# A change to a kernel

A Trainium2 kernel in raw Bass. Each change is traced through the code before it is run; then its result is given, and at the end why.

## The inputs

The reference program's inputs, by name, type and shape:

~~~text
L0_attn_x: float32 [2, 2048, 128]
L0_attn_time_mix_k: float32 [128]
L0_attn_time_mix_v: float32 [128]
L0_attn_time_mix_r: float32 [128]
L0_attn_time_decay: float32 [128]
L0_attn_time_first: float32 [128]
L0_attn_Wk: float32 [128, 128]
L0_attn_Wv: float32 [128, 128]
L0_attn_Wr: float32 [128, 128]
L0_attn_Wo: float32 [128, 128]
L0_attn_ln_w: float32 [128]
L0_attn_ln_b: float32 [128]
L0_ffn_slot_init: float32 [64, 128]
L0_ffn_w1: float32 [256, 64]
L0_ffn_b1: float32 [64]
L0_ffn_w2: float32 [64, 64]
L0_ffn_b2: float32 [64]
L0_ffn_tau: float32 [1]
L0_ffn_Wih: float32 [384, 128]
L0_ffn_Whh: float32 [384, 128]
L0_ffn_bih: float32 [384]
L0_ffn_bhh: float32 [384]
L0_ffn_wq: float32 [128, 32]
L0_ffn_bq: float32 [32]
L0_ffn_wk: float32 [128, 32]
L0_ffn_bk: float32 [32]
L0_ffn_wv: float32 [128, 128]
L0_ffn_bv: float32 [128]
L0_ffn_ln_g: float32 [128]
L0_ffn_ln_b: float32 [128]
L0_ffn_wvp: float32 [128, 128]
L0_ffn_bvp: float32 [128]
L0_ffn_wo: float32 [128, 128]
L0_ffn_bo: float32 [128]
L1_attn_w_rms_mix: float32 [128]
L1_attn_Wg: float32 [128, 128]
L1_attn_bg: float32 [128]
L1_attn_Wv: float32 [128, 128]
L1_attn_bv: float32 [128]
L1_attn_Wd: float32 [128, 128]
L1_attn_bd: float32 [128]
L1_attn_w_rms_attn: float32 [128]
L1_attn_Wqkv: float32 [384, 128]
L1_attn_Wo: float32 [128, 128]
L1_attn_w_rms_ffn: float32 [128]
L1_attn_Wgate: float32 [512, 128]
L1_attn_Wup: float32 [512, 128]
L1_attn_Wout: float32 [128, 512]
L1_ffn_router_ln_scale: float32 [128]
L1_ffn_router_ln_bias: float32 [128]
L1_ffn_router_w: float32 [8, 128]
L1_ffn_router_b: float32 [8]
L1_ffn_expert_ln_scale: float32 [8, 128]
L1_ffn_expert_ln_bias: float32 [8, 128]
L1_ffn_w1: float32 [8, 512, 128]
L1_ffn_b1: float32 [8, 512]
L1_ffn_w2: float32 [8, 128, 512]
L1_ffn_b2: float32 [8, 128]
~~~

## The kernel

This version passes the check below. Parts that the changes do not touch are left out, as marked.

~~~python
from contextlib import ExitStack
import concourse.bass as bass
from concourse import mybir
P = 128
F32 = mybir.dt.float32
BF16 = mybir.dt.bfloat16
U32 = mybir.dt.uint32
ALU = mybir.AluOpType
ACT = mybir.ActivationFunctionType
AX_X = mybir.AxisListType.X
B, T, C = 2, 2048, 128
NTOK = B * T
NT = NTOK // P
TG = 4
GW = TG * P
NG = NT // TG
GB = NG // B
SLOTS = 64
NH, DH, DHP = 16, 8, 9
NPART = 6
QP = (0, 0, 1, 1, 0, 2)
KP = (0, 1, 0, 1, 2, 0)
DFF, NF = 512, 4
E = 8
NEG = -1.0e30
LN_EPS, RMS_EPS, MOE_EPS = 1e-5, 1e-6, 1e-6
HQ = 4
NQ = NH // HQ
R3 = 3
# ... lines 30 to 34 left out
COLS = [("mk", 1), ("mv", 1), ("mr", 1), ("decay", 1), ("first", 1), ("ln_w", 1), ("ln_b", 1), ("bvp", 1),
        ("w_mix", 1), ("bg", 1), ("bv", 1), ("bd", 1), ("w_attn", 1), ("w_ffn", 1), ("rln_s", 1), ("rln_b", 1),
        ("els", 8), ("elb", 8), ("b1", 32)]
ROWS = [("b2", 64), ("tau", 1), ("bih", 384), ("bhh", 384), ("bv", 128), ("ln_g", 128), ("ln_b", 128),
        ("bo", 128), ("router_b", 8), ("iota8", 8)]
def places(pack):
    at, out = 0, {}
    for name, n in pack:
        out[name] = (at, at + n)
        at += n
    return out, at
def build(nc, x, mat0, mat1, mat2, cols, rows, w2s, bqk, b1s, moe_w1, moe_w2, moe_b2, out):
# ... lines 47 to 53 left out
    q_dram = nc.dram_tensor("q_parts", [3, NH, DH, NTOK], BF16, kind="Internal").ap()
    k_dram = nc.dram_tensor("k_parts", [3, NH, DH, NTOK], BF16, kind="Internal").ap()
    with ExitStack() as ctx:
        def sb(name, shape, dt=F32):
            return ctx.enter_context(nc.sbuf_tensor(name, shape, dt))
        def sem(name):
            return ctx.enter_context(nc.semaphore(name))
        M0, M1, M2 = sb("M0", [P, n0]), sb("M1", [P, n1]), sb("M2", [P, n2])
        CO, RO = sb("CO", [P, ncol]), sb("RO", [P, nrow])
        W2S, BQK, B1S = sb("W2S", [64, 64]), sb("BQK", [32, 2]), sb("B1S", [64, 1])
        B2E = sb("B2E", [E, P])
        ACC = sb("ACC", [P, NT, C])
        XN = sb("XN", [P, NT, C + 1])
        BIG = sb("BIG", [P, 4 * NTOK])
        SM = sb("SM", [P, 4096])
        m0 = {k: M0[:, a:b] for k, (a, b) in p0.items()}
        m1 = {k: M1[:, a:b] for k, (a, b) in p1.items()}
        m2 = {k: M2[:, a:b] for k, (a, b) in p2.items()}
        co = {k: CO[:, a:b] for k, (a, b) in pc.items()}
        ro = {k: RO[:, a:b] for k, (a, b) in pr.items()}
        ident = m0["ident"]
        ST = sb("ST", [P, NT, 6])
        MV = sb("MV", [P, NT, 2])
        VE = sb("VE", [P, NT])
        RS = sb("RS", [P, NT])
        MH = sb("MH", [P, NT])
        cst = sb("cst", [P, 16])
        DEC = sb("DEC", [P, GW])
        PS = ctx.enter_context(nc.psum_tensor("PS", [P, 8, 512], F32))
        bank = [PS[:, i, :] for i in range(8)]
        bank4 = [b.rearrange("p (t c) -> p t c", t=TG) for b in bank]
        XH = BIG[:, 0:NTOK].rearrange("p (t c) -> p t c", t=NT)
        XT = BIG[:, NTOK:NTOK + B * (T + 1)].rearrange("p (b t) -> p b t", b=B)
        o = NTOK + B * (T + 1) + 2
        LG = BIG[:, o:o + NT * SLOTS].rearrange("p (t s) -> p t s", t=NT)
        o += NT * SLOTS
        LR = BIG[:, o:o + NT * SLOTS].rearrange("p (t s) -> p t s", t=NT)
        o += NT * SLOTS
        xnT = [BIG[:, o + 512 * i:o + 512 * i + 512] for i in range(2)]
        o += 1024
        R2 = sb("R2", [P, 2048])
        mixed = [[BIG[:, o + 512 * j:o + 512 * j + 512] for j in range(3)], [R2[:, 512 * j:512 * j + 512] for j in range(3)]]
        assert o + 1536 <= 4 * NTOK
        V8 = sb("V8", [P, NT, 8])
# ... lines 98 to 101 left out
        SS = [SM[:, 3072 + 512 * i:3072 + 512 * i + 512] for i in range(2)]
# ... lines 103 to 119 left out
        def meet(eng, k):
            eng.wait_ge(phase_done, k)
        class Steps:
            def __init__(self, eng, s):
                self.eng, self.s, self.n = eng, s, 0
            def __call__(self, ins):
                self.n += 1
                ins.then_inc(self.s, 1)
            def wait(self):
                self.eng.wait_ge(self.s, self.n)
        block = ctx.enter_context(nc.Block())
        def slot_tile(i, n=P):
            return BIG[:, i:i + n]
# ... lines 133 to 143 left out
        SVO = sb("SVO", [SLOTS, B, P])
        XLT = BIG[:, 0:NTOK]
        o = NTOK + B * (T + 1) + 2 + NT * SLOTS
        XR = BIG[:, o:o + NT * P].rearrange("p (t c) -> p t c", t=NT)
        XL = BIG[:, NTOK:2 * NTOK].rearrange("p (t c) -> p t c", t=NT)
# ... lines 149 to 153 left out
        tv_t = [SM[:, 3072 + 512 * i:3584 + 512 * i] for i in range(2)]
        ta_t = [R2[:, 512 * i:512 * i + 512] for i in range(2)]
        hh_t = [R2[:, 1024 + 512 * i:1536 + 512 * i] for i in range(2)]
        alphaT_ready, alphaTs_ready, o_ready, x1_ready = sem("alphaT_ready"), sem("alphaTs_ready"), sem("o_ready"), sem("x1_ready")
        xr2_ready, tr_ready, trs_ready = sem("xr2_ready"), sem("tr_ready"), sem("trs_ready")
        gvd_ready, gate_ready, gvd_used = sem("gvd_ready"), sem("gate_ready"), sem("gvd_used")
        scan_ready, hT_ready, hT_used = sem("scan_ready"), sem("hT_ready"), sem("hT_used")
        xl_ready, xlT_ready, xlTs_ready = sem("xl_ready"), sem("xlT_ready"), sem("xlTs_ready")
        rl_ready, gates_ready = sem("rl_ready"), sem("gates_ready")
        x3T = [SM[:, 512 * i:512 * i + 512] for i in range(2)]
        part = [[SM[:, 1024 + 768 * i + 256 * j:1280 + 768 * i + 256 * j].bitcast(BF16) for j in range(3)] for i in range(2)]
        part2 = [[R2[:, 768 * i + 256 * j:768 * i + 256 * j + 256].bitcast(BF16) for j in range(3)] for i in range(2)]
        rest = [SM[:, 2560 + 512 * i:3072 + 512 * i] for i in range(2)]
        VN = sb("VN", [P, NT, NH, DHP])
        VD = sb("VD", [P, 2, NH, DHP])
        x2_ready = sem("x2_ready")
        x3_ready, x3T_ready, x3Ts_ready = sem("x3_ready"), sem("x3T_ready"), sem("x3Ts_ready")
        qkv_ready, q_split, k_split, v_copied = sem("qkv_ready"), sem("q_split"), sem("k_split"), sem("v_copied")
        q_out, k_out = [sem("q_out0"), sem("q_out1")], [sem("k_out0"), sem("k_out1")]
        o = NTOK
        CW = 2 * P
        QS = [BIG[0:48, o + 2048 * i:o + 2048 * i + 2048].bitcast(BF16).rearrange("p (h t) -> p h t", h=NH) for i in range(2)]
        o += 4096
        KS = [BIG[0:48, o + 3072 * i:o + 3072 * i + 3072].bitcast(BF16).rearrange("p (h t) -> p h t", h=NH) for i in range(2)]
        o += 6144
        assert o <= 4 * NTOK
        SM2 = sb("SM2", [P, (2 + 3 * R3 - 8) * 512])
        tiles4 = [a[:, 512 * i:512 * i + 512].rearrange("p (h k) -> p h k", h=HQ)
                  for a, n in ((SM, 8), (SM2, 3 * R3 - 6)) for i in range(n)]
        D4, P4, PT4, PC4 = tiles4[0:2], tiles4[2:2 + R3], tiles4[2 + R3:2 + 2 * R3], tiles4[2 + 2 * R3:2 + 3 * R3]
        AO = [R2[:, 128 * i:128 * i + 128] for i in range(2)]
        aoT = [R2[:, 256 + 128 * i:384 + 128 * i] for i in range(2)]
        NGT_t = sb("NGT", [P, HQ * P])
        NGT = NGT_t[:, :].rearrange("p (h k) -> p h k", h=HQ)
        zero_col = cst[:, 4:5]
        BLT, G2 = sb("BLT", [P, E]), sb("G2", [P, NT, E])
        NM = sb("NM", [P, 2, HQ])
        RC = sb("RC", [P, NH])
        q_in, k_in = [sem("q_in0"), sem("q_in1")], [sem("k_in0"), sem("k_in1")]
        s_ready, s_used, d_ready, p_ready = sem("s_ready"), sem("s_used"), sem("d_ready"), sem("p_ready")
        pt_ready, pts_ready, pc_ready, pv_ready = sem("pt_ready"), sem("pts_ready"), sem("pc_ready"), sem("pv_ready")
        vd_ready, ao_ready, aoT_ready, aoTs_ready, at_ready, x3_done = sem("vd_ready"), sem("ao_ready"), sem("aoT_ready"), sem("aoTs_ready"), sem("at_ready"), sem("x3_done")
        XF = BIG[:, NTOK:2 * NTOK].rearrange("p (t c) -> p t c", t=NT)
        xfT = [SM[:, 512 * i:512 * i + 512] for i in range(2)]
        th_t = [SM[:, 1024 + 512 * i:1536 + 512 * i] for i in range(2)]
        t1_t = [SM[:, 2048 + 512 * i:2560 + 512 * i] for i in range(2)]
        hf_t = [BIG[:, 2 * NTOK + 2048 * i:2 * NTOK + 2048 * i + 2048] for i in range(2)]
        xf_ready, xfT_ready, xfTs_ready, gu_ready, th_ready, gu_used, ff_ready, ff_used = (
            sem("xf_ready"), sem("xfT_ready"), sem("xfTs_ready"), sem("gu_ready"), sem("th_ready"), sem("gu_used"),
            sem("ff_ready"), sem("ff_used"))
        MW1 = BIG[:, NTOK:2 * NTOK].rearrange("p (e h) -> p e h", e=E)
        MW2 = BIG[:, 2 * NTOK:3 * NTOK].rearrange("p (e f d) -> p e f d", e=E, f=NF)
        HE = [BIG[:, 3 * NTOK + 2048 * i:3 * NTOK + 2048 * i + 2048].rearrange("p (f t) -> p f t", f=NF) for i in range(2)]
        GT = sb("GT", [P, NT, E])
        LE = sb("LE", [P, NT, E])
        B1C = sb("B1C", [P, E * NF])
        BLR = sb("BLR", [P, E])
# ... lines 211 to 216 left out
        def _(sp):
            sp.dma_start(M0[:, :], mat0).then_inc(ld_m0, 16)
            for i in range(4):
                sp.dma_start(ACC[:, 8 * i:8 * i + 8, :], x_v[:, 8 * i:8 * i + 8, :]).then_inc(ld_x[i], 16)
            for dst, src in ((CO, cols), (W2S, w2s), (BQK, bqk), (B1S, b1s), (B2E, moe_b2)):
                sp.dma_start(dst[:, :], src).then_inc(ld_small, 16)
            sp.dma_start(RO[:, :], rows.partition_broadcast(P)).then_inc(ld_small, 16)
            sp.dma_start(M1[:, :], mat1).then_inc(ld_m1, 16)
# ... lines 225 to 235 left out
            for i in range(NT // 2):
                if i >= 2:
                    sp.wait_ge(s_ready, 2 * NQ * (i - 1))
                first = i % (NT // 2 // B) == 0
                for p in range(NPART):
                    sp.dma_start(QS[i % 2][8 * p:8 * p + 8, :, :],
                                 q_dram[QP[p]].rearrange("h d t -> d h t")[:, :, i * CW:(i + 1) * CW]).then_inc(q_in[i % 2], 16)
                    lo = P if first else 0
                    sp.dma_start(KS[i % 2][8 * p:8 * p + 8, :, lo:3 * P],
                                 k_dram[KP[p]].rearrange("h d t -> d h t")[:, :, i * CW - P + lo:(i + 1) * CW]).then_inc(k_in[i % 2], 16)
# ... lines 246 to 253 left out
        def _(pool):
            nc.gpsimd.memset(MH[:, :], -0.5).then_inc(pool_step, 1)
            pool.wait_ge(pool_step, 1)
            def rstd(n):
                pool.wait_ge(var_ready, n)
                nc.gpsimd.tensor_tensor(RS[:, :], VE[:, :], MH[:, :], ALU.pow).then_inc(rstd_ready, 1)
            nc.gpsimd.memset(XT[:, :, 0:1], 0.0).then_inc(fills, 1)
            nc.gpsimd.memset(XN[:, :, C:C + 1], 1.0).then_inc(fills, 1)
            nc.gpsimd.memset(VN[:, :, :, DH:DHP], 1.0).then_inc(fills, 1)
            for n in range(1, 8):
                rstd(n)
            meet(pool, 4)
            for i in range(NT * NQ):
                pool.wait_ge(pts_ready, i + 1)
                if i >= R3:
                    pool.wait_ge(pv_ready, i - R3 + 1)
                nc.gpsimd.tensor_tensor(PC4[i % R3], PT4[i % R3], m2["maskcur"].unsqueeze(1).broadcast_to([P, HQ, P]),
                                        ALU.mult).then_inc(pc_ready, 1)
            rstd(8)
        @block.tensor
        def _(pe):
            mm, tr = nc.tensor.matmul, nc.tensor.transpose
            def transposes(dst, src4, n=P):
                for t in range(TG):
                    last = tr(dst[0:n, t * P:(t + 1) * P], src4[:, t, 0:n], ident)
                return last
            pe.wait_ge(ld_m0, 16)
            pe.wait_ge(col_ready, 2)
            mm(bank[2][0:64, 0:1], m0["w1b"], col_t[:, 3:4], start=True, stop=True).then_inc(pre_mm, 1)
            for g in range(NG + 2):
                if g < NG:
# ... lines 285 to 288 left out
                    if g >= 1:
                        pe.wait_ge(xnTs_ready, g)
                    transposes(bank[1], XN[:, g * TG:(g + 1) * TG, :]).then_inc(xnT_ready, 1)
                if 1 <= g <= NG:
                    i = g - 1
# ... lines 294 to 336 left out
            pe.wait_ge(slot_dve, 2)
            tr(bank[4][:, 0:P], si_t, ident).then_inc(slot_pe, 1)
            pe.wait_ge(slot_act, 1)
            for j in range(2):
# ... lines 341 to 343 left out
            pe.wait_ge(slot_dve, 5)
            tr(bank[4][:, 0:P], sn_t, ident).then_inc(slot_pe, 1)
            pe.wait_ge(slot_act, 4)
            mm(bank[5][0:32, 0:P], m1["wq"], snT_t, start=True, stop=True)
# ... lines 348 to 351 left out
            pe.wait_ge(slot_dve, 8)
            tr(bank[4][:, 0:P], pe_t, ident).then_inc(slot_pe, 1)
            pe.wait_ge(slot_act, 6)
            mm(bank[6][:, P:2 * P], pT_t, vv_t, start=True, stop=True).then_inc(slot_pe, 1)
            pe.wait_ge(slot_dve, 9)
            tr(bank[4][:, 0:P], yy_t, ident).then_inc(slot_pe, 1)
            pe.wait_ge(slot_act, 7)
            mm(bank[5][:, 0:P], m1["wvp"], yT_t, start=True, stop=True).then_inc(slot_pe, 1)
# ... lines 360 to 364 left out
            for g in range(NG + 1):
# ... lines 366 to 369 left out
                if g >= 1:
# ... lines 371 to 374 left out
                    for t in range(TG):
                        last = mm(bank4[1][:, t, :], aT[i % 2][:, t * P:(t + 1) * P], SVO[:, i // GB, :], start=True, stop=True)
                    last.then_inc(o_ready, 1)
            pe.wait_ge(ld_m2, 16)
            for g in range(NG + 3):
# ... lines 380 to 384 left out
                if 1 <= g <= NG:
# ... lines 386 to 389 left out
                    for j, w in enumerate(("Wg", "Wv", "Wd")):
                        last = mm(bank[3 + j], m2[w], xrT[i % 2], start=True, stop=True)
                    last.then_inc(gvd_ready, 1)
                if 2 <= g <= NG + 1:
# ... lines 394 to 397 left out
                    for t in range(TG):
                        last = tr(bank4[6][:, t, :], hh_t[i % 2][:, t * P:(t + 1) * P], ident)
                    last.then_inc(hT_ready, 1)
            for g in range(NG):
# ... lines 402 to 404 left out
                transposes(bank[7], XL[:, g * TG:(g + 1) * TG, :]).then_inc(xlT_ready, 1)
            mm(bank[1][:, 0:E], co["rln_b"].broadcast_to([P, P]), m2["router"], start=True, stop=True)
            pe.wait_ge(col_ready, 4)
            for t in range(NT):
# ... lines 409 to 413 left out
            for g in range(NG + 1):
# ... lines 415 to 419 left out
                if g >= 1:
# ... lines 421 to 426 left out
                    o = 1 + 3 * (i % 2)
                    mm(bank[o], m2["Wqkv"][:, 0:P], x3T[i % 2], start=True, stop=True)
                    mm(bank[o + 1], m2["Wqkv"][:, P:2 * P], x3T[i % 2], start=True, stop=True)
                    for t in range(TG):
                        last = mm(bank4[o + 2][:, t, :], x3T[i % 2][:, t * P:(t + 1) * P], m2["Wqkv"][:, 2 * P:3 * P],
                                  start=True, stop=True)
                    last.then_inc(qkv_ready, 1)
            meet(pe, 4)
            def scores(i):
                c, hq = i // NQ, i % NQ
                r = (c // 2) % 2
                if i % (2 * NQ) == 0:
                    n = 16 * NPART * (c // 4 + 1)
                    pe.wait_ge(q_in[r], n)
                    pe.wait_ge(k_in[r], n)
                if i >= 2:
                    pe.wait_ge(d_ready, i - 1)
                first = c % (NT // B) == 0
                for h in range(HQ):
                    lo = P if first else 0
                    k0 = (c % 2) * P
                    last = mm(bank[2 * (i % 2) + h // 2][:, (h % 2) * 2 * P + lo:(h % 2 + 1) * 2 * P],
                              QS[r][:, hq * HQ + h, (c % 2) * P:(c % 2 + 1) * P],
                              KS[r][:, hq * HQ + h, k0 + lo:k0 + 2 * P], start=True, stop=True)
                last.then_inc(s_ready, 1)
            def weights_turn(i):
                pe.wait_ge(p_ready, i + 1)
                if i >= 2:
                    pe.wait_ge(pts_ready, i - 1)
                for h in range(HQ):
                    last = tr(bank[4 + i % 2][:, h * P:(h + 1) * P], P4[i % R3][:, h, :], ident)
                last.then_inc(pt_ready, 1)
            def weighted(i):
                c, hq = i // NQ, i % NQ
                first = c % (NT // B) == 0
                pe.wait_ge(pc_ready, i + 1)
                if hq == 0:
                    if c >= 1:
                        pe.wait_ge(ao_ready, c)
                    if not first:
                        pe.wait_ge(vd_ready, c + 1)
                for h in range(HQ):
                    hh = hq * HQ + h
                    dst = bank[6][:, hh * DHP:(hh + 1) * DHP]
                    if first:
                        last = mm(dst, PT4[i % R3][:, h, :], VN[:, c, hh, :], start=True, stop=True)
                    else:
                        mm(dst, PT4[i % R3][:, h, :], VN[:, c - 1, hh, :], start=True, stop=False)
                        last = mm(dst, PC4[i % R3][:, h, :], VD[:, c % 2, hh, :], start=False, stop=True)
                last.then_inc(pv_ready, 1)
            def out_proj(c):
                pe.wait_ge(ao_ready, c + 1)
                if c >= 1:
                    pe.wait_ge(x3_done, c)
                tr(bank[7][:, 0:P], AO[c % 2], ident).then_inc(aoT_ready, 1)
            def out_proj2(c):
                pe.wait_ge(aoTs_ready, c + 1)
                mm(bank[7][:, P:2 * P], aoT[c % 2], m2["Wo"], start=True, stop=True).then_inc(at_ready, 1)
            N = NT * NQ
            for i in range(N + 7):
                if i < N:
                    scores(i)
                if 2 <= i <= N + 1:
                    weights_turn(i - 2)
                if 4 <= i <= N + 3:
                    weighted(i - 4)
                if i >= 5 and (i - 5) % NQ == NQ - 1 and (i - 5) // NQ < NT:
                    out_proj((i - 5) // NQ)
                if i >= 6 and (i - 6) % NQ == NQ - 1 and (i - 6) // NQ < NT:
                    out_proj2((i - 6) // NQ)
            meet(pe, 5)
            def gate_up(i):
                for f in range(NF):
                    n = i * NF + f
                    if n >= 2:
                        pe.wait_ge(gu_used, n - 1)
                    mm(bank[1 + 2 * (n % 2)], m2["Wgate"][:, f * P:(f + 1) * P], xfT[i % 2], start=True, stop=True)
                    mm(bank[2 + 2 * (n % 2)], m2["Wup"][:, f * P:(f + 1) * P], xfT[i % 2], start=True,
                       stop=True).then_inc(gu_ready, 1)
            for g in range(NG + 2):
                if g < NG:
                    pe.wait_ge(xf_ready, g + 1)
                    if g >= 1:
                        pe.wait_ge(xfTs_ready, g)
                    transposes(bank[0], XF[:, g * TG:(g + 1) * TG, :]).then_inc(xfT_ready, 1)
                if 1 <= g <= NG:
                    pe.wait_ge(xfTs_ready, g)
                    gate_up(g - 1)
                if g >= 2:
                    i = g - 2
                    pe.wait_ge(gu_used, NF * (i + 1))
                    if i >= 2:
                        pe.wait_ge(ff_used, i - 1)
                    for t in range(TG):
                        for f in range(NF):
                            last = mm(bank4[5 + i % 2][:, t, :], hf_t[i % 2][:, f * GW + t * P:f * GW + (t + 1) * P],
                                      m2["Wout"][:, f * P:(f + 1) * P], start=(f == 0), stop=(f == NF - 1))
                    last.then_inc(ff_ready, 1)
            meet(pe, 6)
# ... lines 526 to 531 left out
            for g in range(NG):
# ... lines 533 to 538 left out
                for t in range(TG):
                    last = mm(bank4[6][:, t, :], gTt[g % 2][:, t * P:(t + 1) * P], B2E[:, :], start=True, stop=True)
                last.then_inc(gb_ready, 1)
            def up(k):
                g, e = k // E, k % E
                if k < E:
                    pe.wait_ge(w1_scaled, e + 1)
                for f in range(NF):
                    n = k * NF + f
                    if n < 4:
                        pe.wait_ge(b1_done, 1)
                    if n >= 4:
                        pe.wait_ge(act_ready, n - 3)
                    mm(bank[n % 4], MW1[:, e, f * P:(f + 1) * P], XLT[:, g * GW:(g + 1) * GW], start=True,
                       stop=True).then_inc(up_ready, 1)
            def down(k):
                g, e = k // E, k % E
                pe.wait_ge(act_ready, NF * (k + 1))
                if k >= 2:
                    pe.wait_ge(dn_used, TG * (k - 1))
                for t in range(TG):
                    for f in range(NF):
                        last = mm(bank4[4 + k % 2][:, t, :], HE[k % 2][:, f, t * P:(t + 1) * P], MW2[:, e, f, :],
                                  start=(f == 0), stop=(f == NF - 1))
                last.then_inc(dn_ready, 1)
# ... lines 564 to 569 left out
        def _(act):
            A = nc.scalar.activation
            act.wait_ge(ld_small, 16 * 6)
            A(col_t[:, 4:5], co["decay"], ACT.Tanh, scale=0.5).then_inc(act_pre, 1)
            A(col_t[:, 1:2], co["first"], ACT.Exp).then_inc(act_pre, 1)
            A(col_t[:, 2:3], ro["tau"], ACT.Abs).then_inc(act_pre, 1)
            act.wait_ge(pre_ready, 1)
            for g in range(NG + 1):
                if g < NG:
# ... lines 579 to 582 left out
                    if g >= 2:
                        act.wait_ge(h1_ready, g - 1)
                    nc.scalar.copy(xnT[g % 2], bank[1]).then_inc(xnTs_ready, 1)
                if g >= 1:
                    i = g - 1
# ... lines 588 to 597 left out
            act.wait_ge(slot_pe, 2)
            nc.scalar.copy(siT_t, bank[4][:, 0:P]).then_inc(slot_act, 1)
            act.wait_ge(slot_dve, 3)
            A(rz_t, rz_t, ACT.Tanh, scale=0.5).then_inc(slot_act, 1)
            act.wait_ge(slot_dve, 4)
            A(n_t, n_t, ACT.Tanh).then_inc(slot_act, 1)
            act.wait_ge(slot_pe, 4)
            nc.scalar.copy(snT_t, bank[4][:, 0:P]).then_inc(slot_act, 1)
            act.wait_ge(slot_dve, 7)
            A(pe_t, sc_t, ACT.Exp, bias=cst[:, 2:3], accum_out=cst[:, 3:4]).then_inc(slot_act, 1)
            act.wait_ge(slot_pe, 7)
            nc.scalar.copy(pT_t, bank[4][:, 0:P]).then_inc(slot_act, 1)
            act.wait_ge(slot_pe, 9)
            nc.scalar.copy(yT_t, bank[4][:, 0:P]).then_inc(slot_act, 1)
            act.wait_ge(slot_pe, 10)
            A(svT_t, bank[5][:, 0:P], ACT.Identity, bias=co["bvp"]).then_inc(slot_act, 1)
            for g in range(NG):
                act.wait_ge(alphaT_ready, g + 1)
                if g >= 2:
                    act.wait_ge(o_ready, g - 1)
                nc.scalar.copy(aT[g % 2], bank[0][0:64, :]).then_inc(alphaTs_ready, 1)
            for g in range(NG + 1):
                if g < NG:
# ... lines 621 to 632 left out
            for g in range(NG):
                act.wait_ge(xlT_ready, g + 1)
                nc.scalar.copy(XLT[:, g * GW:(g + 1) * GW], bank[7]).then_inc(xlTs_ready, 1)
            act.wait_ge(gates_ready, 1)
            A(LE[:, :, :], LE[:, :, :], ACT.Exp).then_inc(gates_ready, 1)
            for g in range(NG + 1):
# ... lines 639 to 643 left out
                if g >= 1:
                    i = g - 1
                    o = 1 + 3 * (i % 2)
                    act.wait_ge(qkv_ready, i + 1)
                    if i >= 2:
                        act.wait_ge(q_out[i % 2], 48 * (i // 2))
                        act.wait_ge(k_out[i % 2], 48 * (i // 2))
                    nc.scalar.copy(part[i % 2][0], bank[o]).then_inc(q_hi, 1)
                    nc.scalar.copy(part2[i % 2][0], bank[o + 1]).then_inc(k_hi, 1)
                    nc.scalar.copy(VN[:, i * TG:(i + 1) * TG, :, 0:DH],
                                   bank[o + 2].rearrange("p (t h d) -> p t h d", t=TG, h=NH)).then_inc(v_copied, 1)
            SC = DH ** -0.5
            def exps(i):
                act.wait_ge(d_ready, i + 1)
                if i >= R3:
                    act.wait_ge(pt_ready, i - R3 + 1)
                A(P4[i % R3], D4[i % 2], ACT.Exp, scale=SC).then_inc(p_ready, 1)
            def turned(i):
                act.wait_ge(pt_ready, i + 1)
                if i >= R3:
                    act.wait_ge(pv_ready, i - R3 + 1)
                    act.wait_ge(pc_ready, i - R3 + 1)
                nc.scalar.copy(PT4[i % R3], bank4[4 + i % 2]).then_inc(pts_ready, 1)
            N = NT * NQ
            for i in range(N + 7):
                if i < N:
                    exps(i)
                if 2 <= i <= N + 1:
                    turned(i - 2)
                if i >= 6 and (i - 6) % NQ == NQ - 1 and (i - 6) // NQ < NT:
                    c = (i - 6) // NQ
                    act.wait_ge(aoT_ready, c + 1)
                    nc.scalar.copy(aoT[c % 2], bank[7][:, 0:P]).then_inc(aoTs_ready, 1)
            for g in range(NG + 1):
                if g < NG:
                    act.wait_ge(xfT_ready, g + 1)
                    if g >= 2:
                        act.wait_ge(gu_ready, NF * (g - 1))
                    A(xfT[g % 2], bank[0], ACT.Identity, bias=zero_col, scale=co["w_ffn"]).then_inc(xfTs_ready, 1)
                if g >= 1:
                    for f in range(NF):
                        n = (g - 1) * NF + f
                        act.wait_ge(gu_ready, n + 1)
                        if n >= 2:
                            act.wait_ge(gu_used, n - 1)
                        A(th_t[n % 2], bank[1 + 2 * (n % 2)], ACT.Tanh, scale=0.5).then_inc(th_ready, 1)
            meet(act, 6)
            for g in range(NG):
                act.wait_ge(gT_ready, g + 1)
                if g >= 2:
                    act.wait_ge(gb_ready, g - 1)
                nc.scalar.copy(gTt[g % 2], bank[7][0:E, :]).then_inc(gTs_ready, 1)
            act.wait_ge(b1_done, 1)
            for k in range(NG * E):
                e = k % E
                if k >= 2:
                    act.wait_ge(dn_ready, k - 1)
# ... lines 701 to 705 left out
        def _(dve):
            V = nc.vector
            st = Steps(dve, dve_step)
            def statistics(src, rms, eps, n, first=0, tiles=NT):
                for t in range(tiles):
                    if src is ACC and n == 1 and t % 8 == 0:
                        dve.wait_ge(ld_x[t // 8], 16)
                    st(V.bn_stats(ST[:, t, :], src[:, t, 0:C]))
                st.wait()
                for t in range(tiles):
                    st(V.bn_aggr(MV[:, t, :], ST[:, t, :]))
                st.wait()
                root_input(rms, eps, n, tiles)
            def root_input(rms, eps, n, tiles=NT):
# ... lines 720 to 730 left out
                else:
                    V.tensor_scalar(VE[:, 0:tiles], v, eps, None, ALU.add).then_inc(var_ready, 1)
            def normalise(dst, src, t):
                return V.tensor_scalar(dst[:, t, 0:C], src[:, t, 0:C], MV[:, t, 0:1], RS[:, t:t + 1], ALU.subtract, ALU.mult)
            def scaled(dst, src, t):
                return V.tensor_scalar(dst[:, t, 0:C], src[:, t, 0:C], RS[:, t:t + 1], None, ALU.mult)
            dve.wait_ge(ld_small, 16 * 6)
            dve.wait_ge(act_pre, 3)
# ... lines 739 to 756 left out
            dve.wait_ge(fills, 3)
            statistics(ACC, False, LN_EPS, 1)
            dve.wait_ge(rstd_ready, 1)
            for t in range(NT):
                st(normalise(XN, ACC, t))
            st.wait()
            st(V.tensor_tensor(ACC[:, :, :], ACC[:, :, :], XN[:, :, 0:C], ALU.add))
            statistics(XN, False, LN_EPS, 2)
            dve.wait_ge(rstd_ready, 2)
            for g in range(NG + 3):
                if g < NG:
                    for t in range(TG):
                        last = normalise(XH, XN, g * TG + t)
                    last.then_inc(xh_ready, 1)
                if 1 <= g <= NG:
# ... lines 772 to 894 left out
            for g in range(NG):
                sl = slice(g * TG, (g + 1) * TG)
                dve.wait_ge(o_ready, g + 1)
                V.tensor_tensor(ACC[:, sl, :], ACC[:, sl, :], bank4[1], ALU.add).then_inc(x1_ready, 1)
            dve.wait_ge(x1_ready, NG)
            statistics(ACC, False, LN_EPS, 4)
            dve.wait_ge(rstd_ready, 4)
            for t in range(NT):
                st(normalise(XN, ACC, t))
            st.wait()
            statistics(XN, False, MOE_EPS, 5)
            dve.wait_ge(rstd_ready, 5)
            for t in range(NT):
                last = normalise(XL, XN, t)
                if t % TG == TG - 1:
                    last.then_inc(xl_ready, 1)
            root_input(True, RMS_EPS, 6)
            dve.wait_ge(rstd_ready, 6)
            for t in range(NT):
                last = scaled(XR, XN, t)
                if t % TG == TG - 1:
                    last.then_inc(xr2_ready, 1)
            dve.wait_ge(ld_m2, 16)
            V.tensor_scalar(BLR[:, :], m2["router"], co["rln_s"], None, ALU.mult).then_inc(col_ready, 1)
            for g in range(NG + 1):
                if g < NG:
# ... lines 921 to 931 left out
                if g >= 1:
                    i = g - 1
                    sl = slice(i * TG, (i + 1) * TG)
                    dve.wait_ge(hT_ready, i + 1)
                    V.scalar_tensor_tensor(out=XN[:, sl, 0:C], in0=bank4[6], scalar=0.5, in1=XN[:, sl, 0:C],
                                           op0=ALU.mult, op1=ALU.add).then_inc(hT_used, 1)
            dve.wait_ge(rl_ready, 1)
# ... lines 939 to 968 left out
            dve.wait_ge(hT_used, NG)
            statistics(XN, True, RMS_EPS, 7)
            dve.wait_ge(rstd_ready, 7)
            for t in range(NT):
                last = scaled(XR, XN, t)
                if t % TG == TG - 1:
                    last.then_inc(x3_ready, 1)
# ... lines 976 to 991 left out
                dve.wait_ge(q_out[r], 48 * NG // 2)
                dve.wait_ge(k_out[r], 48 * NG // 2)
            V.memset(cst[:, 9:10], 0.0).then_inc(phase_done, 1)
            maskp = m2["maskprev"].bitcast(U32).unsqueeze(1).broadcast_to([P, HQ, P])
            PSQ = [PS[:, 2 * r:2 * r + 2, :].rearrange("p b (h k) -> p (b h) k", h=2) for r in range(2)]
            def softmax_input(i):
                c, r = i // NQ, i % 2
                first = c % (NT // B) == 0
                dve.wait_ge(s_ready, i + 1)
                if i >= 2:
                    dve.wait_ge(p_ready, i - 1)
                    dve.wait_ge(d_ready, i - 1)
                prev, cur = PSQ[r][:, :, 0:P], PSQ[r][:, :, P:2 * P]
                st(V.copy_predicated(cur, maskp, NGT if first else prev))
                st.wait()
                st(V.tensor_reduce(NM[:, r, :], cur, AX_X, ALU.max, negate=True))
                st.wait()
                V.tensor_tensor(D4[r], cur, NM[:, r, :].unsqueeze(2).broadcast_to([P, HQ, P]), ALU.add).then_inc(d_ready, 1)
            def v_difference(c):
                if c >= 2:
                    dve.wait_ge(pv_ready, NQ * (c - 1))
                n = max(c, 1)
                V.tensor_tensor(VD[:, c % 2, :, :], VN[:, n, :, :], VN[:, n - 1, :, :], ALU.subtract).then_inc(vd_ready, 1)
            def heads_out(c):
                dve.wait_ge(pv_ready, NQ * (c + 1))
                if c >= 2:
                    dve.wait_ge(aoT_ready, c - 1)
                if c >= 1:
                    dve.wait_ge(ao_ready, c)
                o3 = bank[6][:, 0:NH * DHP].rearrange("p (h d) -> p h d", h=NH)
                st(V.reciprocal(RC[:, :], o3[:, :, DH]))
                st.wait()
                V.tensor_tensor(AO[c % 2].rearrange("p (h d) -> p h d", h=NH), o3[:, :, 0:DH],
                                RC[:, :].unsqueeze(2).broadcast_to([P, NH, DH]), ALU.mult).then_inc(ao_ready, 1)
            def residual(c):
                dve.wait_ge(at_ready, c + 1)
                V.tensor_tensor(XN[:, c, 0:C], XN[:, c, 0:C], bank[7][:, P:2 * P], ALU.add).then_inc(x3_done, 1)
            N = NT * NQ
            for i in range(N + 8):
                if i % NQ == 2 and i < N:
                    v_difference(i // NQ)
                if i < N:
                    softmax_input(i)
                if i >= 5 and (i - 5) % NQ == NQ - 1 and (i - 5) // NQ < NT:
                    heads_out((i - 5) // NQ)
                if i >= 7 and (i - 7) % NQ == NQ - 1 and (i - 7) // NQ < NT:
                    residual((i - 7) // NQ)
            dve.wait_ge(x3_done, NT)
            V.memset(cst[:, 9:10], 0.0).then_inc(phase_done, 1)
            statistics(XN, True, RMS_EPS, 8)
            dve.wait_ge(rstd_ready, 8)
            for t in range(NT):
                last = scaled(XF, XN, t)
                if t % TG == TG - 1:
                    last.then_inc(xf_ready, 1)
            def ff_add(i):
                sl = slice(i * TG, (i + 1) * TG)
                dve.wait_ge(ff_ready, i + 1)
                V.scalar_tensor_tensor(out=XN[:, sl, 0:C], in0=bank4[5 + i % 2], scalar=0.5, in1=XN[:, sl, 0:C],
                                       op0=ALU.mult, op1=ALU.add).then_inc(ff_used, 1)
            for g in range(NG + 1):
                if g < NG:
                    for f in range(NF):
                        n = g * NF + f
                        dve.wait_ge(th_ready, n + 1)
                        if f == 0 and g >= 2:
                            dve.wait_ge(ff_ready, g - 1)
                        if n >= 2:
                            dve.wait_ge(gu_used, n - 1)
                        st(V.scalar_tensor_tensor(out=t1_t[n % 2], in0=th_t[n % 2], scalar=1.0, in1=bank[1 + 2 * (n % 2)],
                                                  op0=ALU.add, op1=ALU.mult))
                        st.wait()
# ... lines 1064 to 1067 left out
            dve.wait_ge(ff_used, NG)
            st(V.tensor_tensor(ACC[:, :, :], ACC[:, :, :], XN[:, :, 0:C], ALU.add))
            st.wait()
            V.memset(cst[:, 9:10], 0.0).then_inc(phase_done, 1)
# ... lines 1072 to 1075 left out
            for g in range(NG):
                sl = slice(g * TG, (g + 1) * TG)
                dve.wait_ge(gb_ready, g + 1)
                V.tensor_tensor(ACC[:, sl, :], ACC[:, sl, :], bank4[6], ALU.add).then_inc(gb_used, 1)
            dve.wait_ge(gb_used, NG)
            for k in range(NG * E):
# ... lines 1082 to 1085 left out
                for t in range(TG):
                    n = g * TG + t
                    V.scalar_tensor_tensor(out=ACC[:, n, :], in0=bank4[4 + k % 2][:, t, :], scalar=GT[:, n, e:e + 1],
                                           in1=ACC[:, n, :], op0=ALU.mult, op1=ALU.add).then_inc(dn_used, 1)
def kernel(**inp):
# ... lines 1091 to 1094 left out
    def arr(name):
        return np.asarray(inp[name])
    def pack(spec, have):
        return np.ascontiguousarray(np.concatenate([have[n].reshape(have[n].shape[0], -1) for n, _ in spec], axis=1))
# ... lines 1099 to 1103 left out
    mat0 = pack(MAT0, {"Wk": arr(a + "Wk").T, "Wv": arr(a + "Wv").T, "Wr": arr(a + "Wr").T, "Wo": arr(a + "Wo").T,
                       "w1a": w1[:C], "w1b": w1[C:], "slotT": slot.T, "slotT2": np.tile(slot.T, (1, B)),
                       "slot2": np.tile(slot, (B, 1)), "ident": np.eye(P, dtype=fp)})
# ... lines 1107 to 1110 left out
    mat2 = pack(MAT2, {"Wg": arr(t + "Wg").T, "Wv": arr(t + "Wv").T, "Wd": arr(t + "Wd").T, "Wqkv": arr(t + "Wqkv").T,
                       "Wo": arr(t + "Wo").T, "Wgate": arr(t + "Wgate").T, "Wup": arr(t + "Wup").T, "Wout": wout,
                       "maskprev": (q > k).astype(fp), "maskcur": (k <= q).astype(fp), "router": arr(m + "router_w").T})
    cols = pack(COLS, {"mk": arr(a + "time_mix_k")[:, None], "mv": arr(a + "time_mix_v")[:, None],
                       "mr": arr(a + "time_mix_r")[:, None], "decay": arr(a + "time_decay")[:, None],
                       "first": arr(a + "time_first")[:, None], "ln_w": arr(a + "ln_w")[:, None],
                       "ln_b": arr(a + "ln_b")[:, None], "bvp": arr(f + "bvp")[:, None],
                       "w_mix": arr(t + "w_rms_mix")[:, None], "bg": arr(t + "bg")[:, None], "bv": arr(t + "bv")[:, None],
# ... lines 1119 to 1130 left out
    }
    nc = bacc.Bacc("TRN2", target_bir_lowering=False, num_devices=1)
    arrays, args = {}, []
    for name, v in host.items():
        v = np.ascontiguousarray(v)
        arrays[f"in_{name}"] = v
        args.append(nc.dram_tensor(f"in_{name}", v.shape, mb.dt.from_np(v.dtype), kind="ExternalInput").ap())
    out = nc.dram_tensor("out_x", (NTOK, C), F32, kind="ExternalOutput").ap()
# ... lines 1139 to 1142 left out
~~~

## The check

Each version is built for the chip and then run in the instruction-level simulator with its race detector on. The run must end, and the outputs must be finite and agree with the reference within bounds. A version can fail by a data race, a semaphore race, a deadlock, NaN or inf, wrong values, a read of memory that it has not written, or a refusal by the build. The simulator fills memory that was never written with NaN and refuses most reads of bytes that still belong to an earlier tile.

## Change 1, to the kernel above

~~~diff
--- before.py
+++ after.py
@@ -181,8 +181,10 @@
         tiles4 = [a[:, 512 * i:512 * i + 512].rearrange("p (h k) -> p h k", h=HQ)
                   for a, n in ((SM, 8), (SM2, 3 * R3 - 6)) for i in range(n)]
         D4, P4, PT4, PC4 = tiles4[0:2], tiles4[2:2 + R3], tiles4[2 + R3:2 + 2 * R3], tiles4[2 + 2 * R3:2 + 3 * R3]
-        AO = [R2[:, 128 * i:128 * i + 128] for i in range(2)]
-        aoT = [R2[:, 256 + 128 * i:384 + 128 * i] for i in range(2)]
+        AO = [R2[:, 512 * i:512 * i + 512].rearrange("p (t c) -> p t c", t=TG) for i in range(2)]
+        aoT = R2[:, 1024:1536].rearrange("p (t c) -> p t c", t=TG)
+        OT = [R2[:, 1536 + 128 * i:1664 + 128 * i] for i in range(2)]
+        ot_copied, o_turned, zero_bank = sem("ot_copied"), sem("o_turned"), sem("zero_bank")
         NGT_t = sb("NGT", [P, HQ * P])
         NGT = NGT_t[:, :].rearrange("p (h k) -> p h k", h=HQ)
         zero_col = cst[:, 4:5]
@@ -460,40 +462,51 @@
                 c, hq = i // NQ, i % NQ
                 first = c % (NT // B) == 0
                 pe.wait_ge(pc_ready, i + 1)
-                if hq == 0:
-                    if c >= 1:
-                        pe.wait_ge(ao_ready, c)
-                    if not first:
-                        pe.wait_ge(vd_ready, c + 1)
+                if i >= 1:
+                    pe.wait_ge(ot_copied, i)
+                if hq == 0 and not first:
+                    pe.wait_ge(vd_ready, c + 1)
                 for h in range(HQ):
                     hh = hq * HQ + h
-                    dst = bank[6][:, hh * DHP:(hh + 1) * DHP]
+                    dst = bank[6][32 * h:32 * h + DHP, 0:P]
                     if first:
-                        last = mm(dst, PT4[i % R3][:, h, :], VN[:, c, hh, :], start=True, stop=True)
+                        last = mm(dst, VN[:, c, hh, :], PT4[i % R3][:, h, :], start=True, stop=True)
                     else:
-                        mm(dst, PT4[i % R3][:, h, :], VN[:, c - 1, hh, :], start=True, stop=False)
-                        last = mm(dst, PC4[i % R3][:, h, :], VD[:, c % 2, hh, :], start=False, stop=True)
+                        mm(dst, VN[:, c - 1, hh, :], PT4[i % R3][:, h, :], start=True, stop=False)
+                        last = mm(dst, VD[:, c % 2, hh, :], PC4[i % R3][:, h, :], start=False, stop=True)
                 last.then_inc(pv_ready, 1)
-            def out_proj(c):
-                pe.wait_ge(ao_ready, c + 1)
-                if c >= 1:
-                    pe.wait_ge(x3_done, c)
-                tr(bank[7][:, 0:P], AO[c % 2], ident).then_inc(aoT_ready, 1)
-            def out_proj2(c):
-                pe.wait_ge(aoTs_ready, c + 1)
-                mm(bank[7][:, P:2 * P], aoT[c % 2], m2["Wo"], start=True, stop=True).then_inc(at_ready, 1)
+            def sums_turn(i):
+                c, hq = i // NQ, i % NQ
+                pe.wait_ge(ot_copied, i + 1)
+                if hq == 0 and c >= 1:
+                    pe.wait_ge(ao_ready, c)
+                tr(bank[7][:, hq * P:(hq + 1) * P], OT[i % 2], ident).then_inc(o_turned, 1)
+            def out_proj(g):
+                pe.wait_ge(ao_ready, TG * (g + 1))
+                for t in range(TG):
+                    last = tr(bank4[6][:, t, :], AO[g % 2][:, t, :], ident)
+                last.then_inc(aoT_ready, 1)
+            def out_proj2(g):
+                pe.wait_ge(aoTs_ready, g + 1)
+                for t in range(TG):
+                    last = mm(bank4[6][:, t, :], aoT[:, t, :], m2["Wo"], start=True, stop=True)
+                last.then_inc(at_ready, 1)
             N = NT * NQ
-            for i in range(N + 7):
+            NP = TG * NQ
+            pe.wait_ge(zero_bank, 1)
+            for i in range(N + 8):
                 if i < N:
                     scores(i)
                 if 2 <= i <= N + 1:
                     weights_turn(i - 2)
+                if 5 <= i <= N + 4:
+                    sums_turn(i - 5)
+                if i >= 7 and (i - 7) % NP == NP - 1:
+                    out_proj((i - 7) // NP)
+                    out_proj2((i - 7) // NP)
+                    pe.wait_ge(x3_done, (i - 7) // NP + 1)
                 if 4 <= i <= N + 3:
                     weighted(i - 4)
-                if i >= 5 and (i - 5) % NQ == NQ - 1 and (i - 5) // NQ < NT:
-                    out_proj((i - 5) // NQ)
-                if i >= 6 and (i - 6) % NQ == NQ - 1 and (i - 6) // NQ < NT:
-                    out_proj2((i - 6) // NQ)
             meet(pe, 5)
             def gate_up(i):
                 for f in range(NF):
@@ -665,15 +678,21 @@
                     act.wait_ge(pc_ready, i - R3 + 1)
                 nc.scalar.copy(PT4[i % R3], bank4[4 + i % 2]).then_inc(pts_ready, 1)
             N = NT * NQ
-            for i in range(N + 7):
+            for i in range(N + 8):
+                if i >= 7 and (i - 7) % (TG * NQ) == TG * NQ - 1:
+                    g = (i - 7) // (TG * NQ)
+                    act.wait_ge(aoT_ready, g + 1)
+                    nc.scalar.copy(aoT, bank4[6]).then_inc(aoTs_ready, 1)
                 if i < N:
                     exps(i)
                 if 2 <= i <= N + 1:
                     turned(i - 2)
-                if i >= 6 and (i - 6) % NQ == NQ - 1 and (i - 6) // NQ < NT:
-                    c = (i - 6) // NQ
-                    act.wait_ge(aoT_ready, c + 1)
-                    nc.scalar.copy(aoT[c % 2], bank[7][:, 0:P]).then_inc(aoTs_ready, 1)
+                if 4 <= i <= N + 3:
+                    j = i - 4
+                    act.wait_ge(pv_ready, j + 1)
+                    if j >= 2:
+                        act.wait_ge(o_turned, j - 1)
+                    nc.scalar.copy(OT[j % 2], bank[6][:, 0:P]).then_inc(ot_copied, 1)
             for g in range(NG + 1):
                 if g < NG:
                     act.wait_ge(xfT_ready, g + 1)
@@ -1013,30 +1032,32 @@
                 n = max(c, 1)
                 V.tensor_tensor(VD[:, c % 2, :, :], VN[:, n, :, :], VN[:, n - 1, :, :], ALU.subtract).then_inc(vd_ready, 1)
             def heads_out(c):
-                dve.wait_ge(pv_ready, NQ * (c + 1))
-                if c >= 2:
-                    dve.wait_ge(aoT_ready, c - 1)
+                dve.wait_ge(o_turned, NQ * (c + 1))
+                if c >= 2 * TG and c % TG == 0:
+                    dve.wait_ge(aoT_ready, c // TG - 1)
                 if c >= 1:
                     dve.wait_ge(ao_ready, c)
-                o3 = bank[6][:, 0:NH * DHP].rearrange("p (h d) -> p h d", h=NH)
+                o3 = bank[7].rearrange("p (h d) -> p h d", h=NH)
                 st(V.reciprocal(RC[:, :], o3[:, :, DH]))
                 st.wait()
-                V.tensor_tensor(AO[c % 2].rearrange("p (h d) -> p h d", h=NH), o3[:, :, 0:DH],
+                V.tensor_tensor(AO[c // TG % 2][:, c % TG, :].rearrange("p (h d) -> p h d", h=NH), o3[:, :, 0:DH],
                                 RC[:, :].unsqueeze(2).broadcast_to([P, NH, DH]), ALU.mult).then_inc(ao_ready, 1)
-            def residual(c):
-                dve.wait_ge(at_ready, c + 1)
-                V.tensor_tensor(XN[:, c, 0:C], XN[:, c, 0:C], bank[7][:, P:2 * P], ALU.add).then_inc(x3_done, 1)
+            def residual(g):
+                sl = slice(g * TG, (g + 1) * TG)
+                dve.wait_ge(at_ready, g + 1)
+                V.tensor_tensor(XN[:, sl, 0:C], XN[:, sl, 0:C], bank4[6], ALU.add).then_inc(x3_done, 1)
             N = NT * NQ
+            V.memset(bank[6][:, :], 0.0).then_inc(zero_bank, 1)
             for i in range(N + 8):
                 if i % NQ == 2 and i < N:
                     v_difference(i // NQ)
+                if i >= 6 and (i - 6) % NQ == NQ - 1 and (i - 6) // NQ < NT:
+                    heads_out((i - 6) // NQ)
                 if i < N:
                     softmax_input(i)
-                if i >= 5 and (i - 5) % NQ == NQ - 1 and (i - 5) // NQ < NT:
-                    heads_out((i - 5) // NQ)
-                if i >= 7 and (i - 7) % NQ == NQ - 1 and (i - 7) // NQ < NT:
-                    residual((i - 7) // NQ)
-            dve.wait_ge(x3_done, NT)
+                if i >= 7 and (i - 7) % (TG * NQ) == TG * NQ - 1:
+                    residual((i - 7) // (TG * NQ))
+            dve.wait_ge(x3_done, NG)
             V.memset(cst[:, 9:10], 0.0).then_inc(phase_done, 1)
             statistics(XN, True, RMS_EPS, 8)
             dve.wait_ge(rstd_ready, 8)
~~~

### Trace

1. The hunks, in order.
 - Buffers: `AO` becomes two [P, 4, 128] tiles at R2 0:1024. `aoT` is one tile at R2 1024:1536, and `OT` is two 128-column tiles at R2 1536:1792. Three semaphores are added.
 - PE: `weighted` swaps its operands and writes `bank[6][32 * h:32 * h + DHP, 0:P]`. `sums_turn` transposes OT into bank 7. `out_proj`/`out_proj2` work per four chunks in bank 6. The loop runs to N + 8.
 - ACT: it copies bank 6 to OT for each i, and to aoT for each group.
 - DVE: `heads_out` reads bank 7, `residual` reads `bank4[6]`, and bank 6 is zeroed once. `heads_out` now precedes `softmax_input`.

2. Constants. NQ = 16 // 4 = 4, N = 32 * 4 = 128, and NP = 16. R2 has 2048 columns and the last new one ends at 1792, so everything fits without new SBUF.

3. Operands of `weighted`. Before, out[q, d] was PT.T @ V. Now lhsT = `VN[:, c, hh, :]` [128, 9] and rhs = PT [128, 128] give out[d, q] of [9, 128], which matches the slice 32h:32h+9. The starts are 0, 32, 64 and 96, and the Trainium skill's TensorE page names exactly these as legal output starts. K is 128 throughout, so no two row tiles are in play.

4. Does a `start=True` destroy another head's sum? The skill's PSUM page says `first_mm` clears one bank over the quadrants written. Head h owns quadrant h, and its second matmul follows at once, before the next head starts. Accumulation holds.

5. Rows 9..31 of each quadrant are not written by `weighted`, yet ACT copies `bank[6][:, 0:P]` on all 128 partitions. Are they NaN? `V.memset(bank[6][:, :], 0.0)` fills them, and `pe.wait_ge(zero_bank, 1)` precedes the PE loop. The memset is fp32, so it is a legal PSUM write. After the first group, `out_proj2` leaves finite projections in those rows. Clearing bits does not clear data. After the transpose they land in columns 9..31 of a head's block of 32, which nobody reads.

6. Layout after the turn. Head hh = 4 hq + h lands in bank 7 at column 128 hq + 32 h = 32 hh. `bank[7].rearrange("p (h d) -> p h d", h=NH)` gives d = 32, so `o3[:, :, DH]` is the sum of weights. For c not first it is sum(PT * 1) + PC * (1 - 1), as before. Values agree.

7. Bank 6, pair by pair. `weighted(j)` waits `ot_copied >= j`, so the copy of j-1 has ended. ACT's copy j waits `pv_ready >= j + 1`. `OT[j % 2]` is overwritten after `o_turned >= j - 1`, which is the turn of j-2. For j = 0, 1 there is no earlier reader. Both directions are covered.

8. Bank 7. `sums_turn(4c)` waits `ao_ready >= c`, after the multiply of `heads_out(c-1)`. `heads_out(c)` waits `o_turned >= 4(c+1)`. No same-time access remains. RC is protected by `ao_ready >= c`.

9. Group turn, PE trip i = 22: (22 - 7) % 16 = 15, g = 0. `weighted(17)` was issued at i = 21. `sums_turn(17)` at i = 22 waits `ot_copied >= 18`, so bank 6 is free before `out_proj(0)`. That waits `ao_ready >= 4`, from `heads_out(3)` at DVE i = 21. ACT copies aoT at the head of its own trip 22, then `out_proj2` waits `aoTs_ready >= 1`. PE waits `x3_done >= 1` before `weighted(18)`. The three engines take bank 6 in turn.

10. Can that trip deadlock? ACT reaches trip 22 after copy 17, needing `pv_ready >= 18` (PE trip 21) and `o_turned >= 16` (`sums_turn(15)`, PE trip 20). DVE reaches `residual(0)` at trip 22 after `softmax_input(22)`, needing s_ready 23 (PE trip 22, issued before the out projection) and p_ready 21 (ACT trip 20). `v_difference(5)` in that trip needs pv_ready 16, from PE trip 19. PE's `weights_turn(20)` needs p_ready 21. No cycle.

11. An ordinary trip. `sums_turn(4c+4)` at PE trip 4c+9 waits `ao_ready >= c+1` from `heads_out(c)` at DVE trip 4c+9. That needs `o_turned >= 4c+4`, PE trip 4c+8, and softmax up to 4c+8, whose scores are already issued. Since `heads_out` stands before `softmax_input` there, it adds no dependence on the same PE trip. `turned(i-2)` needs pv_ready i-4, which PE trip i-1 gives. It flows.

12. Tail. `sums_turn(127)` is at i = 132, `heads_out(31)` at i = 133, and group 7 at i = 134. All lie below 136. `x3_done` reaches 8 and both `dve.wait_ge(x3_done, NG)` and PE agree.

13. AO and aoT reuse. At c = 8, DVE waits `aoT_ready >= 1`, so the turn of group 0 from AO[0] is finished. At c = 12 the value 2 covers AO[1]. The single `aoT` of group g+1 is written after `aoT_ready >= g+2`. PE reaches that turn only past `x3_done >= g+1`, which follows `at_ready` of the matmul reading the old aoT.

14. R2's older users. `part2` covers 0:1536 and its DMAs are collected by DVE's `k_out` waits before phase_done. `hh_t` covered 1024:2048. Its PE reads precede `hT_ready`, and DVE then waits `hT_used` 8. ACT's first OT write follows d_ready, which DVE gives after all of this. Whether an unseen later name aliases R2 does not show; PE's last OT and aoT reads precede phase 5 in any case.

15. The memset of bank 6 against the previous phase. Group 7 there has o = 4, so V sits in bank 6 and ACT reads it last, giving `v_copied`. The memset follows the phase_done increment on DVE. Does DVE wait v_copied 8 first? Lines 976 to 991 are left out. `k_hi` of group 7 precedes that ACT copy and would not cover it. `v_difference(0)` reads VN with no printed wait, which suggests a collected `v_copied` wait but proves it only for early groups. This remains open. PE's own writes there are ordered: ACT copies q and k only after `qkv_ready`.

16. Removed waits. `ao_ready` before hq == 0 guarded bank 6 and is replaced by `ot_copied`. `x3_done` per chunk guarded bank 7 and is replaced by `ao_ready` in `sums_turn` and the group wait. `pv_ready` in `heads_out` is implied by `o_turned`. VD reuse keeps `pv_ready >= 4(c-1)`, and VN is untouched.

17. Next phase. `ff_ready` matmuls write banks 5 and 6 after meet 5, which DVE signals past its last residual read. ACT's own copies are behind it through `aoTs_ready`. Three more semaphores look small against the 256 on the core, of which some are reserved.

18. Weighing. Indices, layout, quadrants, stale rows and waits all close in the printed lines. The riskiest access is the whole-bank-6 sharing at the group turn, closed by `pe.wait_ge(x3_done, (i - 7) // NP + 1)`. The one doubt is the zeroing against ACT's last V copy, which would be a data race. The forecast is a pass.

Verdict before the run: it passes the check (chance of passing: 77 in 100).

### Result

The version passed the check.

## Why change 1 passed

A near version deadlocked:

~~~text
DeadlockException: Deadlock detected!
simulate(): machine quiescent with 22 timeline(s) still parked — deadlock:
  Core 0: ACT waits for DVE, DVE waits for PE, PE waits for ACT.
  Core 0: ACT is stuck at I-7151 (EventSemaphore, just before kernel.py:673): d_ready (Sem183) is 22 and must be >= 23. DVE I-10372 (TensorTensor, kernel.py:1028) would add 1, but comes 4 instructions after I-10364, where DVE is stuck; 105 more instructions would add to it.
[cut]
~~~

From that version to this one:

~~~diff
--- before.py
+++ after.py
@@ -680,12 +680,12 @@
             N = NT * NQ
             for i in range(N + 8):
+                if i >= 7 and (i - 7) % (TG * NQ) == TG * NQ - 1:
+                    g = (i - 7) // (TG * NQ)
+                    act.wait_ge(aoT_ready, g + 1)
+                    nc.scalar.copy(aoT, bank4[6]).then_inc(aoTs_ready, 1)
                 if i < N:
                     exps(i)
                 if 2 <= i <= N + 1:
                     turned(i - 2)
-                if i >= 7 and (i - 7) % (TG * NQ) == TG * NQ - 1:
-                    g = (i - 7) // (TG * NQ)
-                    act.wait_ge(aoT_ready, g + 1)
-                    nc.scalar.copy(aoT, bank4[6]).then_inc(aoTs_ready, 1)
                 if 4 <= i <= N + 3:
                     j = i - 4
@@ -1054,8 +1054,8 @@
                 if i >= 6 and (i - 6) % NQ == NQ - 1 and (i - 6) // NQ < NT:
                     heads_out((i - 6) // NQ)
+                if i < N:
+                    softmax_input(i)
                 if i >= 7 and (i - 7) % (TG * NQ) == TG * NQ - 1:
                     residual((i - 7) // (TG * NQ))
-                if i < N:
-                    softmax_input(i)
             dve.wait_ge(x3_done, NG)
             V.memset(cst[:, 9:10], 0.0).then_inc(phase_done, 1)
~~~

The weak place is trip 22, where one group's projection passes through PE, ACT and DVE. PE's `out_proj2(0)` waits `aoTs_ready` 1, and after it the PE loop waits `x3_done` 1. In this version ACT copies aoT before `exps(22)`, and DVE issues `softmax_input(22)` before `residual(0)`.

The near version had both orders reversed. ACT stood at `exps(22)`, waiting `d_ready` 23. That agrees with the message: value 22, must be >= 23. The increment is the TensorTensor of `softmax_input(22)`, behind the point where DVE is stuck. That point is likely `dve.wait_ge(at_ready, g + 1)` in `residual(0)`; the message does not name the semaphore. `at_ready` comes from `out_proj2(0)`, which waits for ACT's aoT copy, placed after `exps(22)`. The ring closes.

By the code either move alone cuts it (not run). With softmax first, its needs are already met: `s_ready` 23 from `scores(22)` earlier in PE trip 22, and `p_ready` 21 from ACT trip 20. With the aoT copy first, ACT no longer needs `d_ready` 23 before feeding PE.

The rule comes from code and message: each engine's waits block all its later instructions.

On a chip. No chip run of this version is shown, and a pass in the simulator leaves that open.

The trace in hindsight. The forecast was right. Steps 9 and 10 decided it: "ACT copies aoT at the head of its own trip 22" and `residual(0)` "after `softmax_input(22)`" are exactly the two orders the near version reversed. Their values recount: `ot_copied` 18, `s_ready` 23, `p_ready` 21, `pv_ready` 16 and 18, `o_turned` 16. Step 18 named the shared bank 6 and PE's `x3_done` wait as the main risk; that wait guards the data, while the two orders of steps 9 and 10 keep the ring open. Step 15 rested on left-out lines: the zeroing of bank 6 against ACT's last V copy. The clean run with the race detector settles that doubt for the checker; the ordering line remains unprinted.

To carry over. When work moves from once per chunk to once per group inside a software pipeline over several in-order engines, trace the first group trip on every engine: check that no engine waits for the group result before issuing what another engine needs in order to produce it.
